# A change to a kernel

A Trainium2 kernel in raw Bass. Each change is traced through the code before it is run; then its result is given, and at the end why.

## The inputs

The reference program's inputs, by name, type and shape:

~~~text
x: float32 [12500, 48]
src: int32 [200000]
dst: int32 [200000]
edge_attr_32: float32 [200000, 32]
edge_attr_48: float32 [200000, 48]
L0_gnn_W1: float32 [128, 128]
L0_gnn_b1: float32 [128]
L0_gnn_W2: float32 [128, 48]
L0_gnn_b2: float32 [48]
L1_gnn_eps: float32 [1]
~~~

## The kernel

This version passes the check below. Parts that the changes do not touch are left out, as marked.

~~~python
from contextlib import ExitStack
import concourse.bass as bass
from concourse import mybir
F32 = mybir.dt.float32
BF16 = mybir.dt.bfloat16
I32 = mybir.dt.int32
U32 = mybir.dt.uint32
ALU = mybir.AluOpType
ACT = mybir.ActivationFunctionType
AX = mybir.AxisListType
N = 12500
D = 48
DE = 32
H = 128
E = 200000
P = 128
TILES = 4
GE = P * TILES
UNROLL = 4
WIN = 48
GROUPS = -(-E // GE)
ITERS = -(-GROUPS // UNROLL)
LAST = GROUPS - 1 - (ITERS - 1) * UNROLL
SLOTS = ITERS * UNROLL
EPAD = SLOTS * GE
HALVES = SLOTS // 2
CHUNKS = 10
CN = N // CHUNKS
CB = 10
NP = CN // CB
PAIRS = SLOTS // 2
PARTS = 3
HB = CB // 2
PIECES = 2 * CHUNKS
EARLY = CHUNKS - 1
NORM_ITER = ITERS - 1 - 2 * EARLY
ACCW = P * ITERS
XROWS = N + 1
TROWS = -(-(XROWS + P) // P) * P
NORM_EPS = 1e-5
SHARES = (range(0, CHUNKS // 2), range(CHUNKS // 2, CHUNKS))
ROUND = 1.5 * 2 ** 23
assert CHUNKS * NP * CB == N and NP <= P and ACCW >= N and ITERS <= P and CB * D <= GE and WIN + D + DE == P
assert UNROLL * GE + SLOTS * TILES + TROWS // P * D <= ACCW
def build(nc, x, xT, src_tiles, dst_tiles, dst_groups, e32, e48, w1, w2, b1, b2, eps, ident, iota, center, normed,
          src_rows, src_columns, places, earlier, spare, out):
    ctx = ExitStack()
    with ctx:
        def sb(name, shape, dt=F32):
            return ctx.enter_context(nc.sbuf_tensor(name, shape, dt))
        def pb(name, shape, dt=F32):
            return ctx.enter_context(nc.psum_tensor(name, shape, dt))
        def sem(name):
            return ctx.enter_context(nc.semaphore(name))
        def sems(name, n):
            return [sem(f"{name}{k}") for k in range(n)]
        x1_dram = nc.dram_tensor("x1_dram", (N, D), F32, kind="Internal").ap()
        table = [nc.dram_tensor(f"table{n}_dram", (TROWS, D), F32, kind="Internal").ap() for n in range(2)]
        ident_sb = sb("ident_sb", [P, P])
        iota_sb = sb("iota_sb", [P, WIN])
# ... lines 61 to 81 left out
        idx = sb("idx", [P, UNROLL, TILES], U32)
        edge = sb("edge", [P, UNROLL, TILES, P])
        e48_sb = sb("e48_sb", [P, UNROLL, TILES, D])
        x_win = sb("x_win", [D, UNROLL, WIN])
        w_edge = sb("w_edge", [P, UNROLL, H])
        edgeT = sb("edgeT", [P, 2, GE])
        hT = sb("hT", [H, 2, GE])
        pre1 = sb("pre1", [P, 2, TILES, D])
        msg = sb("msg", [P, 2, TILES, D])
        first_rows = sb("first_rows", [NP, 3, P], I32)
        src_row = sb("src_row", [NP, 2, P], I32)
        row_place = sb("row_place", [NP, P])
        places_sb = sb("places_sb", [NP, CHUNKS])
        at_place = sb("at_place", [NP, 2, CHUNKS, P], BF16)
        src_col = sb("src_col", [P, PAIRS], I32)
        col_place = sb("col_place", [P, PAIRS])
        col_rest = sb("col_rest", [P, PAIRS])
        picked = sb("picked", [P, CB, D])
        split_rest = sb("split_rest", [NP, 1, HB * D])
        acc = [sb("acc0", [P, ACCW]), sb("acc1", [P, ACCW])]
        x1_parts = (acc[0][0:NP, 0:N].rearrange("p (c n) -> p c n", c=CHUNKS)[:, :, 0:PARTS * CB * D // 2].bitcast(BF16)
                    .rearrange("p c (a n) -> p c a n", a=PARTS))
        dst_g = acc[1][0:ITERS, 0:UNROLL * GE].bitcast(I32)
        dst_t = acc[1][:, UNROLL * GE:UNROLL * GE + SLOTS * TILES].bitcast(I32)
        zero_table = acc[1][:, UNROLL * GE + SLOTS * TILES:UNROLL * GE + SLOTS * TILES + TROWS // P * D]
        staged = sb("staged", [D, CN])
        feats = sb("feats", [NP, PIECES, HB * D])
# ... lines 109 to 123 left out
        target = sb("target", [P, 1], U32)
        addend = sb("addend", [P, D])
        ps_t = [pb(f"ps_t{k}", [P, GE]) for k in range(2)]
        ps_h = [pb(f"ps_h{k}", [H, GE]) for k in range(2)]
        ps_a = pb("ps_a", [WIN, H])
        ps_m = pb("ps_m", [P, TILES, D])
        ps_s = pb("ps_s", [D, WIN])
        ps_nodes = pb("ps_nodes", [P, GE])
        ps_picked = [ps[:, 0:CB * D] for ps in ps_h]
        ps_row, ps_merged = ps_t[1][:, 0:P], ps_h[1][:, 0:D]
        s_dst_g = sem("s_dst_g")
        s_dst_t = sem("s_dst_t")
        s_ident = sem("s_ident")
        s_normed = sem("s_normed")
        s_const = sem("s_const")
        s_set = sem("s_set")
        s_table = sem("s_table")
        s_spread = sem("s_spread")
        s_wide = sem("s_wide")
        s_windows = sem("s_windows")
        s_n_wide = sem("s_n_wide")
        s_known = sem("s_known")
        s_prologue = sem("s_prologue")
        s_general = sem("s_general")
        s_passed = sem("s_passed")
        s_xT = sem("s_xT")
        s_x = sem("s_x")
        s_x1 = sem("s_x1")
        s_out = sem("s_out")
        N_CONST = 19
        def layer_sems(n):
            per_slot = {"idx": 2, "edges": 2, "window": UNROLL, "rows": UNROLL, "src_row": 2}
            counts = ("onehot", "awin", "stat", "trans", "edgeT", "pre", "h", "msgp", "sum", "msg", "seg", "acc",
                      "parts", "place", "places", "rest", "ten", "picked", "staged", "nodes",
                      "resid", "square", "var", "std", "rstd", "norm")
            return {**{w: sems(f"s{n}_{w}", k) for w, k in per_slot.items()}, **{w: sem(f"s{n}_{w}") for w in counts}}
        def general_sems(n):
            counts = ("zeroed", "table", "idx", "edges", "dst", "rows", "trans", "edgeT", "pre", "h", "msgp", "sum",
                      "msg", "row", "same", "merged", "addend", "added", "step")
            return {w: sem(f"g{n}_{w}") for w in counts}
        S0, S1 = layer_sems(0), layer_sems(1)
        G0, G1 = general_sems(0), general_sems(1)
        block = ctx.enter_context(nc.Block())
        def wait_group(eng, s, i, u, back=0):
            if isinstance(i, int) and UNROLL * i + u - back < 0:
                return
            eng.wait_ge(s, i * UNROLL + (u - back + 1))
        def wait_count(eng, s, h, per, n):
            if isinstance(h, int) and per * h + n <= 0:
                return
            eng.wait_ge(s, h * per + n)
        def peeled(eng, body, count):
            body(0)
            with eng.Fori(1, count) as i:
                body(i)
        def layer(eng, body):
            body(0, None)
            with eng.Fori(1, NORM_ITER) as i:
                body(i, None)
            with eng.Fori(0, EARLY) as c:
                for h in range(2):
                    body(c * 2 + (NORM_ITER + h), (c, h))
            body(ITERS - 1, None)
        def number(piece, after=0):
            return piece[0] * 2 + (piece[1] + after)
        def gathered(S, u):
            return TILES - 1 if S is S1 and u % 2 else TILES
        def groups_of(i):
            return range(LAST + 1 if last_iteration(i) else UNROLL)
        def first_iteration(i):
            return isinstance(i, int) and i == 0
        def last_iteration(i):
            return isinstance(i, int) and i == ITERS - 1
        def first_group(i, u):
            return first_iteration(i) and u == 0
        def last_group(i, u):
            return last_iteration(i) and u == LAST
        def by_width(eng, general, windowed):
            eng.wait_ge(s_known, 2)
            wide_groups = eng.value_load(n_wide_i[0:1, 0:1], min_val=0, max_val=SLOTS)
            with eng.If(wide_groups > 0):
                general()
            with eng.Else():
                windowed()
        def one(t, piece):
            return t[:, bass.ds(number(piece), 1)]
        def nodes_in_psum(piece):
            bank = ps_t[0] if isinstance(piece[0], int) and piece[1] else ps_nodes
            return bank[0:NP, 0:HB * D].unsqueeze(1)
        def chunks_of(nodes):
            return nodes.rearrange("p (c h) n -> p c (h n)", h=2)
        def by_chunk(sums):
            return sums[0:D, 0:N].rearrange("d (c n) -> d c n", c=CHUNKS)
        def by_node(dram):
            return dram.rearrange("(c p k) f -> p c (k f)", c=CHUNKS, p=NP)
        def store_chunk(sp, n, c):
            S, dram, nodes, done = ((S0, x1_dram, feats, s_x1), (S1, out, resid, s_out))[n]
            sp.wait_ge(S["norm"], number((c, 1), 1))
            sp.dma_start(by_node(dram)[:, bass.ds(c, 1)], chunks_of(nodes)[:, bass.ds(c, 1)]).then_inc(done, 16)
        @block.sync
        def _(sp):
            def load_idx(done, i, h, slot):
                sp.dma_start(idx[:, slot:slot + 2, :].rearrange("p g t -> p (g t)"),
                             src_tiles[:, bass.ds(i * (UNROLL * TILES) + h * 2 * TILES, 2 * TILES)]).then_inc(done, 16)
            def next_idx(S, gathered_in, i, h):
                for u in (2 * h, 2 * h + 1):
                    sp.wait_ge(S["rows"][u], gathered_in * (16 * gathered(S, u)) + 16 * gathered(S, u))
                load_idx(S["idx"][h], i, h, 2 * h)
            def load_e32(done, half, slot):
                sp.dma_start(edge[:, slot:slot + 2, :, 2 * D:P].rearrange("p g t f -> p (g t) f"),
                             e32[bass.ds(half, 1), :, :].rearrange("a p (t f) -> (a p) t f", f=DE)).then_inc(done, 16)
            def load_e48(done, half, slot):
                sp.dma_start(e48_sb[:, slot:slot + 2, :, :].rearrange("p g t f -> p (g t f)"),
                             e48[bass.ds(half, 1), :, :].rearrange("a p n -> (a p) n")).then_inc(done, 16)
            load_idx(S0["idx"][0], 0, 0, 0)
            sp.dma_start(dst_g, dst_groups).then_inc(s_dst_g, 16)
            load_idx(S0["idx"][1], 0, 1, 2)
            sp.dma_start(dst_t, dst_tiles).then_inc(s_dst_t, 16)
            def loads0(i, c):
                for u in groups_of(i):
# ... lines 244 to 249 left out
                    first = sp.value_load(base_row[0:1, bass.ds(i * UNROLL + u, 1)], min_val=0, max_val=N - WIN)
                    sp.dma_start(x_win[:, u, :], xT[:, bass.ds(first, WIN)]).then_inc(S0["window"][u], 16)
                if not last_iteration(i):
                    next_idx(S0, i, i + 1, 0)
                if c is not None:
                    store_chunk(sp, 0, c)
            def loads1(i, c):
                for h in range(2):
                    wait_group(sp, S1["sum"], i, 2 * h + 1, back=UNROLL)
                    load_e48(S1["edges"][h], i * 2 + h, 2 * h)
                    if not last_iteration(i):
                        sp.dma_start(src_row[:, h, :], src_rows[bass.ds(i * 2 + (h + 3), 1), :].to_broadcast([NP, P])).then_inc(S1["src_row"][h], 16)
                    if h == 0 and not first_iteration(i):
                        next_idx(S1, i - 1, i, 1)
                if first_iteration(i):
                    store_chunk(sp, 0, EARLY)
                if not last_iteration(i):
                    next_idx(S1, i, i + 1, 0)
                if c is not None:
                    store_chunk(sp, 1, c)
            def loads_and_stores(loads):
                with sp.Fori(1, NORM_ITER + 2) as i:
                    loads(i, None)
                with sp.Fori(0, EARLY - 1) as c:
                    loads(c * 2 + (NORM_ITER + 2), c)
                    loads(c * 2 + (NORM_ITER + 3), None)
                loads(ITERS - 1, EARLY - 1)
            def windowed():
                loads0(0, None)
                loads_and_stores(loads0)
                sp.wait_ge(S0["trans"], GROUPS)
                load_idx(S1["idx"][0], 0, 0, 0)
                load_idx(S1["idx"][1], 0, 1, 2)
                loads1(0, None)
                loads_and_stores(loads1)
                store_chunk(sp, 1, EARLY)
                sp.wait_ge(s_x1, 16 * CHUNKS)
                sp.wait_ge(s_out, 16 * CHUNKS)
            def general_layer(G, n):
                def loads(h):
                    wait_count(sp, G["added"], h, 32 * TILES, 0)
                    sp.dma_start(idx[:, 0:2, :].rearrange("p g t -> p (g t)"),
                                 src_tiles[:, bass.ds(h * 2 * TILES, 2 * TILES)]).then_inc(G["idx"], 16)
                    (load_e48 if n else load_e32)(G["edges"], h, 0)
                sp.wait_ge(G["zeroed"], 1)
                sp.dma_start(table[n].rearrange("(p r) f -> p (r f)", p=P), zero_table).then_inc(G["table"], 16)
                peeled(sp, loads, HALVES)
                sp.wait_ge(G["added"], 16 * TILES * SLOTS)
                sp.wait_ge(G["table"], 16)
                sp.dma_start(chunks_of(resid), by_node(table[n][0:N, :])).then_inc(G["table"], 16)
            def general():
                for u in range(UNROLL):
                    sp.wait_ge(S0["rows"][u], 16 * TILES)
                sp.dma_start(chunks_of(feats), by_node(x[0:N, :])).then_inc(s_x, 16)
                general_layer(G0, 0)
                for c in range(CHUNKS):
                    store_chunk(sp, 0, c)
                sp.wait_ge(s_x1, 16 * CHUNKS)
                general_layer(G1, 1)
                for c in range(CHUNKS):
                    store_chunk(sp, 1, c)
                sp.wait_ge(s_out, 16 * CHUNKS)
            by_width(sp, general, windowed)
        @block.gpsimd
        def _(pool):
            def gather(cols, rows_of, index, done):
                pool.indirect_dma_start(out=cols, out_offset=None, in_=rows_of,
                                        in_offset=bass.IndirectOffsetOnAxis(ap=index, axis=0)).then_inc(done, 16)
            def gathers(S, rows_of, read, i):
                for u in groups_of(i):
                    pool.wait_ge(S["idx"][u // 2], i * 16 + 16)
                    wait_group(pool, S[read], i, u, back=UNROLL)
                    pool.sem_inc(s_passed, 1)
                    for t in range(gathered(S, u)):
                        gather(edge[:, u, t, D:2 * D], rows_of, idx[:, u, t:t + 1], S["rows"][u])
            gathers(S0, x, "trans", 0)
            def windowed():
                def others(S, rows_of, read):
                    with pool.Fori(1, ITERS - 1) as i:
                        gathers(S, rows_of, read, i)
                    gathers(S, rows_of, read, ITERS - 1)
                others(S0, x, "trans")
                pool.wait_ge(s_x1, 16 * CHUNKS)
                gathers(S1, x1_dram, "sum", 0)
                others(S1, x1_dram, "sum")
            def general_layer(G, n):
                def steps(h):
                    for u in range(2):
                        pool.wait_ge(G["idx"], h * 16 + 16)
                        wait_count(pool, G["dst"], h, 2, u + 1)
                        pool.sem_inc(s_passed, 1)
# ... lines 341 to 352 left out
            def general():
                for u in range(UNROLL):
                    pool.wait_ge(S0["rows"][u], 16 * TILES)
                general_layer(G0, 0)
                pool.wait_ge(s_x1, 16 * CHUNKS)
                general_layer(G1, 1)
            by_width(pool, general, windowed)
        @block.scalar
        def _(act):
            act.dma_start(ident_sb[:, :], ident).then_inc(s_ident, 16)
            act.dma_start(normed_sb[:, :], normed).then_inc(s_normed, 16)
            for dst, src in ((iota_sb[:, :], iota), (w1_dst[:, :], w1[0:D, :]), (w2_sb[:, :], w2), (b1_sb[:, :], b1),
                             (places_sb[:, :], places), (src_col[:, :], src_columns),
                             (first_rows[:, 0, :], src_rows[0:1, :].to_broadcast([NP, P])),
                             (first_rows[:, 1, :], src_rows[1:2, :].to_broadcast([NP, P])),
                             (first_rows[:, 2, :], src_rows[2:3, :].to_broadcast([NP, P])),
                             (b2_sb[:, :], b2.to_broadcast([P, D])), (res_scale[:, :], eps.to_broadcast([P, 1])),
                             (center_sb[:, :], center), (w_full[:, :], w1), (earlier_sb[:, :], earlier),
                             (spare_sb[:, :], spare)):
                act.dma_start(dst, src).then_inc(s_const, 16)
            for u in range(UNROLL):
                act.dma_start(w_edge[D:P, u, :], w1[D:P, :]).then_inc(s_const, 16)
            act.dma_start(acc[0][0:D, 0:N], xT).then_inc(s_xT, 16)
            act.wait_ge(s_const, 16 * N_CONST)
            def squares(S, slot, centred):
                nc.scalar.activation(square[:, slot:slot + 1, :], centred, ACT.Square).then_inc(S["square"], 1)
            def deviations(S, c):
                act.wait_ge(S["var"], number(c, 1))
                nc.scalar.activation(one(std, c), one(var, c), ACT.Sqrt, bias=norm_eps[0:NP, :], scale=1.0 / D).then_inc(S["std"], 1)
            def squares_of_sums(n, S, c):
                act.wait_ge(S["resid" if n else "nodes"], number(c, 1))
                squares(S, c[1], one(resid, c) if n else nodes_in_psum(c))
            def norm_steps_after(n, S, i, c, u):
                if c is not None and c[1] == 0 and u == 0:
                    act.wait_ge(S["acc"], i * UNROLL)
                    nc.scalar.activation(staged[:, :].unsqueeze(1), by_chunk(acc[n])[:, bass.ds(c[0], 1), :],
                                         ACT.Copy).then_inc(S["staged"], 1)
            def steps0(i, c):
                for u in groups_of(i):
                    wait_group(act, S0["pre"], i, u, back=2)
                    wait_group(act, S0["trans"], i, u)
                    nc.scalar.activation(edgeT[:, u % 2, :], ps_t[u % 2][:, :], ACT.Copy).then_inc(S0["edgeT"], 1)
                    if c is not None and u == 2:
                        squares_of_sums(0, S0, c)
                    if c is not None and u == 3:
                        deviations(S0, c)
                    wait_group(act, S0["pre"], i, u, back=UNROLL)
                    wait_group(act, S0["awin"], i, u)
                    nc.scalar.activation(w_edge[0:WIN, u, :], ps_a[:, :], ACT.Copy).then_inc(S0["stat"], 1)
                    wait_group(act, S0["msgp"], i, u, back=2)
                    wait_group(act, S0["pre"], i, u)
                    nc.scalar.activation(hT[:, u % 2, :], ps_h[u % 2][:, :], ACT.Relu, bias=b1_sb[:, :]).then_inc(S0["h"], 1)
                    norm_steps_after(0, S0, i, c, u)
            def steps1(i, c):
                for u in groups_of(i):
                    if c is not None and u == 3:
                        squares_of_sums(1, S1, c)
                    wait_group(act, S1["seg"], i, u, back=2)
                    wait_group(act, S1["sum"], i, u)
                    nc.scalar.activation(msg[:, u % 2, :, :], pre1[:, u % 2, :, :], ACT.Relu).then_inc(S1["msg"], 1)
                    norm_steps_after(1, S1, i, c, u)
                    if c is not None and u == 3:
                        deviations(S1, c)
            def windowed():
                for n, S, steps in ((0, S0, steps0), (1, S1, steps1)):
                    layer(act, steps)
                    for h in range(2):
                        squares_of_sums(n, S, (EARLY, h))
                    for h in range(2):
                        deviations(S, (EARLY, h))
            def norm(S):
                for m in range(PIECES + 1):
                    if m < PIECES:
                        if m >= 2:
                            act.wait_ge(S["var"], m - 1)
                        act.wait_ge(S["resid"], m + 1)
                        squares(S, m % 2, one(resid, divmod(m, 2)))
                    if m >= 1:
                        deviations(S, divmod(m - 1, 2))
            def general_steps0(h):
                for u in range(2):
                    wait_count(act, G0["trans"], h, 2, u + 1)
                    nc.scalar.activation(edgeT[:, 0, :], ps_t[0][:, :], ACT.Copy).then_inc(G0["edgeT"], 1)
                    wait_count(act, G0["pre"], h, 2, u + 1)
                    nc.scalar.activation(hT[:, 0, :], ps_h[0][:, :], ACT.Relu, bias=b1_sb[:, :]).then_inc(G0["h"], 1)
            def general_steps1(h):
                for u in range(2):
                    wait_count(act, G1["sum"], h, 2, u + 1)
                    nc.scalar.activation(msg[:, 0, :, :], pre1[:, 0, :, :], ACT.Relu).then_inc(G1["msg"], 1)
            def general():
                peeled(act, general_steps0, HALVES)
                norm(S0)
                peeled(act, general_steps1, HALVES)
                norm(S1)
            act.wait_ge(s_set, 1)
            nc.scalar.activation(root_eps[:, :], norm_eps[:, :], ACT.Sqrt).then_inc(s_table, 1)
            act.wait_ge(s_table, 1)
            by_width(act, general, windowed)
        @block.tensor
        def _(pe):
# ... lines 453 to 460 left out
            def sum_messages(S, i, u, back):
                wait_group(pe, S["acc"], i, u, back=back + 1)
                wait_group(pe, S["msg"], i, u, back=back)
                v = (u - back) % UNROLL
                for t in range(TILES):
                    last = nc.tensor.matmul(ps_s[:, :], lhsT=msg[:, v % 2, t, :], rhs=edge[:, v, t, 0:WIN],
                                            start=(t == 0), stop=(t == TILES - 1))
                last.then_inc(S["seg"], 1)
            def output_layer(i, u, back):
                v = (u - back) % UNROLL
                wait_group(pe, S0["msg"], i, u, back=back + 1)
                wait_group(pe, S0["h"], i, u, back=back)
                for t in range(TILES):
                    last = nc.tensor.matmul(ps_m[:, t, :], lhsT=hT[:, v % 2, t * P:(t + 1) * P], rhs=w2_sb[:, :],
                                            start=True, stop=True)
                last.then_inc(S0["msgp"], 1)
            def steps0(i, c):
                for u in groups_of(i):
                    pe.wait_ge(S0["window"][u], i * 16 + 16)
                    wait_group(pe, S0["stat"], i, u, back=1)
                    pe.wait_ge(S0["edges"][u // 2], i * 16 + 16)
                    wait_group(pe, S0["onehot"], i, u)
                    wait_group(pe, S0["edgeT"], i, u, back=2)
                    pe.wait_ge(S0["rows"][u], i * (16 * TILES) + 16 * TILES)
                    for t in range(TILES):
                        last = nc.tensor.transpose(ps_t[u % 2][:, t * P:(t + 1) * P], edge[:, u, t, :], ident_sb[:, :])
                    last.then_inc(S0["trans"], 1)
                    nc.tensor.matmul(ps_a[:, :], lhsT=x_win[:, u, :], rhs=w1_dst[:, :], start=True, stop=True).then_inc(S0["awin"], 1)
                    if not first_group(i, u):
                        output_layer(i, u, 1)
                    wait_group(pe, S0["stat"], i, u)
                    wait_group(pe, S0["h"], i, u, back=2)
                    wait_group(pe, S0["edgeT"], i, u)
                    nc.tensor.matmul(ps_h[u % 2][:, :], lhsT=w_edge[:, u, :], rhs=edgeT[:, u % 2, :], start=True, stop=True).then_inc(S0["pre"], 1)
                    if not first_group(i, u):
                        sum_messages(S0, i, u, 1)
                    if c is not None and u == 1:
                        pe.wait_ge(S0["staged"], c[0] + 1)
                        to_nodes(S0, staged[:, :], c)
            def steps1(i, c):
                for u in groups_of(i):
                    wait_group(pe, S1["onehot"], i, u)
                    sum_messages(S1, i, u, 0)
                    if c is not None and u == 1:
                        pe.wait_ge(S1["staged"], c[0] + 1)
                        to_nodes(S1, staged[:, :], c)
                    if not last_iteration(i):
                        pick_rows(i * 2 + (u // 2 + 2), u // 2, SHARES[u % 2])
            def pick_rows(q, odd, chunks):
                if 0 in chunks:
                    pe.wait_ge(S1["places"], q + 1)
                for c in chunks:
                    for part in range(PARTS):
                        last = nc.tensor.matmul(ps_picked[odd], lhsT=at_place[:, odd, c, :], rhs=x1_parts[:, c, part, :],
                                                start=(c == 0 and part == 0), stop=(c == CHUNKS - 1 and part == PARTS - 1))
                if CHUNKS - 1 in chunks:
                    last.then_inc(S1["ten"], 1)
            def to_nodes(S, sums, c):
                for k in range(HB):
                    first = c[1] * HB + k
                    last = nc.tensor.matmul(nodes_in_psum(c)[:, 0, k * D:(k + 1) * D], lhsT=sums[:, first:first + (NP - 1) * CB + 1:CB],
                                            rhs=center_sb[:, :], start=True, stop=True)
                last.then_inc(S["nodes"], 1)
            def last_to_nodes(S, n):
                pe.wait_ge(S["acc"], GROUPS)
                for h in range(2):
                    to_nodes(S, acc[n][0:D, EARLY * CN:N], (EARLY, h))
            def windowed():
                layer(pe, steps0)
                output_layer(ITERS - 1, LAST + 1, 1)
                sum_messages(S0, ITERS - 1, LAST + 1, 1)
                last_to_nodes(S0, 0)
                pe.wait_ge(S0["parts"], 4 * PIECES)
                pick_rows(0, 0, range(CHUNKS))
                pick_rows(1, 1, range(CHUNKS))
                layer(pe, steps1)
                last_to_nodes(S1, 1)
            def merge_tiles(G, h, u):
                for t in range(TILES):
                    n = u * TILES + t
                    wait_count(pe, G["dst"], h, 2, u + 1)
                    wait_count(pe, G["same"], h, 2 * TILES, n)
                    nc.tensor.transpose(ps_row, dst_f[:, t:t + 1].to_broadcast([P, P]), ident_sb[:, :]).then_inc(G["row"], 1)
                    wait_count(pe, G["addend"], h, 2 * TILES, n)
                    wait_count(pe, G["msg"], h, 2, u + 1)
                    wait_count(pe, G["same"], h, 2 * TILES, n + 1)
                    nc.tensor.matmul(ps_merged, lhsT=same[:, :], rhs=msg[:, 0, t, :], start=True, stop=True).then_inc(G["merged"], 1)
            def general_steps0(h):
                for u in range(2):
                    pe.wait_ge(G0["edges"], h * 16 + 16)
                    wait_count(pe, G0["rows"], h, 64 * TILES, (u + 1) * 32 * TILES)
                    for t in range(TILES):
                        last = nc.tensor.transpose(ps_t[0][:, t * P:(t + 1) * P], edge[:, u, t, :], ident_sb[:, :])
                    last.then_inc(G0["trans"], 1)
                    wait_count(pe, G0["edgeT"], h, 2, u + 1)
                    nc.tensor.matmul(ps_h[0][:, :], lhsT=w_full[:, :], rhs=edgeT[:, 0, :], start=True, stop=True).then_inc(G0["pre"], 1)
                    wait_count(pe, G0["h"], h, 2, u + 1)
                    for t in range(TILES):
# ... lines 559 to 561 left out
            def general_steps1(h):
                for u in range(2):
                    merge_tiles(G1, h, u)
            def general():
                pe.wait_ge(s_known, 2)
                peeled(pe, general_steps0, HALVES)
                peeled(pe, general_steps1, HALVES)
            by_width(pe, general, windowed)
        @block.vector
        def _(dve):
            def linked(s):
                count = [0]
                def link(ins):
                    count[0] += 1
                    ins.then_inc(s, 1)
                    dve.wait_ge(s, count[0])
                return link
            link = linked(s_prologue)
# ... lines 580 to 588 left out
            nc.vector.tensor_tensor(spread[:, :, :], ident_sb[0:ITERS, 0:ITERS].unsqueeze(2).to_broadcast([ITERS, ITERS, UNROLL]),
                                    base[:, :].unsqueeze(1).to_broadcast([ITERS, ITERS, UNROLL]), ALU.mult).then_inc(s_spread, 1)
            dve.wait_ge(s_normed, 16)
            nc.vector.tensor_scalar(late[:, :], base[:, :], normed_sb[:, :], None, ALU.is_lt)
            link(nc.vector.tensor_reduce(high[:, :], by_group, AX.X, ALU.max))
            link(nc.vector.tensor_tensor(high[:, :], high[:, :], base[:, :], ALU.subtract))
            nc.vector.scalar_tensor_tensor(wide[:, :], high[:, :], float(WIN), late[:, :], ALU.is_ge, ALU.max).then_inc(s_wide, 1)
            dve.wait_ge(s_windows, 1)
            nc.vector.tensor_copy(base_row[:, :], ps_t[0][0:1, 0:SLOTS]).then_inc(s_known, 1)
            dve.wait_ge(s_n_wide, 1)
            link(nc.vector.tensor_reduce(n_wide[:, :], ps_t[1][0:1, 0:UNROLL], AX.X, ALU.add))
            nc.vector.tensor_copy(n_wide_i[:, :], n_wide[:, :]).then_inc(s_known, 1)
            dve.wait_ge(s_dst_t, 16)
            link(nc.vector.tensor_tensor(rel[:, :, :], dst_t.rearrange("p (g t) -> p g t", t=TILES),
                                         ps_t[0][:, 0:SLOTS].unsqueeze(2).to_broadcast([P, SLOTS, TILES]), ALU.subtract))
            dve.wait_ge(s_const, 16 * N_CONST)
            link(nc.vector.tensor_scalar(res_scale[:, :], res_scale[:, :], 2.0, None, ALU.add))
            def onehot(S, i, u, ahead=0):
                wait_group(dve, S["seg"], i, u, back=UNROLL - ahead)
                for t in range(TILES):
                    last = nc.vector.tensor_scalar(edge[:, (u + ahead) % UNROLL, t, 0:WIN], iota_sb[:, :],
                                                   rel[:, bass.ds(i * UNROLL + u + ahead, 1), t], None, ALU.is_equal)
                last.then_inc(S["onehot"], 1)
            def accumulate(S, n, i, u, back):
                first = dve.value_load(base_row[0:1, bass.ds(i * UNROLL + (u - back), 1)], min_val=0, max_val=N - WIN)
                wait_group(dve, S["acc"], i, u, back=back + 1)
                wait_group(dve, S["seg"], i, u, back=back)
                nc.vector.tensor_tensor(acc[n][0:D, bass.ds(first, WIN)], acc[n][0:D, bass.ds(first, WIN)], ps_s[:, :], ALU.add).then_inc(S["acc"], 1)
            def add_b2(done, slot):
                nc.vector.tensor_tensor(msg[:, slot, :, :], ps_m[:, :, :], b2_sb[:, :].unsqueeze(1).to_broadcast([P, TILES, D]),
                                        ALU.add).then_inc(done, 1)
            def offset_messages(i, u, back):
                wait_group(dve, S0["seg"], i, u, back=back + 2)
                wait_group(dve, S0["msgp"], i, u, back=back)
                add_b2(S0["msg"], (u - back) % 2)
            def steps0(i, c):
                nc.vector.tensor_copy(acc[1][0:D, bass.ds(i * P, P)], zeros[:, :])
                for u in groups_of(i):
                    if not last_group(i, u):
                        onehot(S0, i, u, ahead=1)
                    if not first_group(i, u):
                        offset_messages(i, u, 1)
                    norm_steps(S0, c, u, in_psum, feats)
                    if not first_group(i, u):
                        accumulate(S0, 0, i, u, 1)
            def tenths(ins, place, done, count):
                nc.vector.tensor_scalar(place, ins, 1.0 / CB, 0.5 / CB - 0.5, ALU.mult, ALU.add).then_inc(done, 1)
                dve.wait_ge(done, count)
                nc.vector.tensor_scalar(place, place, ROUND, None, ALU.add).then_inc(done, 1)
                dve.wait_ge(done, count + 1)
            def find_rests():
                done = S1["rest"]
                tenths(src_col[:, :], col_place[:, :], done, 1)
                nc.vector.tensor_scalar(col_rest[:, :], col_place[:, :], -ROUND, -float(CB), ALU.add, ALU.mult).then_inc(done, 1)
                dve.wait_ge(done, 3)
                nc.vector.tensor_tensor(col_rest[:, :], col_rest[:, :], src_col[:, :], ALU.add).then_inc(done, 1)
                dve.wait_ge(done, 4)
            def find_places(q, odd, row):
                if not isinstance(q, int) or q >= 2:
                    dve.wait_ge(S1["ten"], q - 1)
                tenths(row, row_place[:, :], S1["place"], q * 2 + 1)
                nc.vector.tensor_tensor(at_place[:, odd, :, :], row_place[:, :].unsqueeze(1).to_broadcast([NP, CHUNKS, P]),
                                        places_sb[:, :].unsqueeze(2).to_broadcast([NP, CHUNKS, P]), ALU.is_equal).then_inc(S1["places"], 1)
            def select_rows(q, odd, u):
                dve.wait_ge(S1["ten"], q + 1)
                nc.vector.scalar_tensor_tensor(picked[:, :, :], iota_sb[:, 0:CB].unsqueeze(2).to_broadcast([P, CB, D]),
                                               col_rest[:, bass.ds(q, 1)], ps_picked[odd].rearrange("p (k f) -> p k f", f=D),
                                               ALU.is_equal, ALU.mult).then_inc(S1["picked"], 1)
                dve.wait_ge(S1["picked"], q * 2 + 1)
                nc.vector.tensor_reduce(edge[:, u, TILES - 1, D:2 * D], picked[:, :, :].rearrange("p k f -> p f k"), AX.X,
                                        ALU.add).then_inc(S1["picked"], 1)
            def steps1(i, c):
                for u in groups_of(i):
                    if not last_group(i, u):
                        onehot(S1, i, u, ahead=1)
                    if u % 2 == 0 and u + 1 in groups_of(i):
                        select_rows(i * 2 + u // 2, u // 2, u + 1)
                    if u % 2 and not last_iteration(i):
                        dve.wait_ge(S1["src_row"][u // 2], i * 16 + 16)
                        find_places(i * 2 + (u // 2 + 3), (u // 2 + 1) % 2, src_row[:, u // 2, :])
                    if u % 2:
                        dve.wait_ge(S1["picked"], i * 4 + (2 * (u // 2) + 2))
                    wait_group(dve, S1["msg"], i, u, back=2)
                    dve.wait_ge(S1["edges"][u // 2], i * 16 + 16)
                    dve.wait_ge(S1["rows"][u], i * (16 * gathered(S1, u)) + 16 * gathered(S1, u))
                    nc.vector.tensor_tensor(pre1[:, u % 2, :, :], edge[:, u, :, D:2 * D], e48_sb[:, u, :, :], ALU.add).then_inc(S1["sum"], 1)
                    if not first_group(i, u):
                        accumulate(S1, 1, i, u, 1)
                    norm_steps(S1, c, u, in_resid, resid)
            def as_nodes(t):
                return t.rearrange("p c (k f) -> p (c k) f", f=D)
            def flat(t):
                return t.rearrange("p c k -> p (c k)")
            def over_features(t):
                return flat(t).unsqueeze(2).to_broadcast([NP, HB, D])
            def add_residual(S, c):
                dve.wait_ge(S["nodes"], number(c, 1))
                nc.vector.scalar_tensor_tensor(one(resid, c), one(feats, c), res_scale[0:NP, :], nodes_in_psum(c),
                                               ALU.mult, ALU.add).then_inc(S["resid"], 1)
            def sum_squares(S, c):
                dve.wait_ge(S["square"], number(c, 1))
                nc.vector.tensor_reduce(flat(one(var, c)), as_nodes(square[:, c[1]:c[1] + 1, :]), AX.X, ALU.add).then_inc(S["var"], 1)
            def divide(S, c, centred, nodes):
                dve.wait_ge(S["std"], number(c, 1))
                nc.vector.reciprocal(one(rstd, c), one(std, c)).then_inc(S["rstd"], 1)
                dve.wait_ge(S["rstd"], number(c, 1))
                nc.vector.tensor_tensor(as_nodes(one(nodes, c)), centred, over_features(one(rstd, c)), ALU.mult).then_inc(S["norm"], 1)
            def in_psum(c):
                return as_nodes(nodes_in_psum(c))
            def in_resid(c):
                return as_nodes(one(resid, c))
            def split(c):
                x1, rest, done = one(feats, c), split_rest[:, :, :], S0["parts"]
                part = [x1_parts[:, bass.ds(c[0], 1), a, c[1] * HB * D:(c[1] + 1) * HB * D] for a in range(PARTS)]
                dve.wait_ge(S0["norm"], number(c, 1))
                nc.vector.tensor_scalar(part[0], x1, 0.0, None, ALU.add).then_inc(done, 1)
                dve.wait_ge(done, number(c) * 4 + 1)
                nc.vector.tensor_tensor(rest, x1, part[0], ALU.subtract).then_inc(done, 1)
                dve.wait_ge(done, number(c) * 4 + 2)
                nc.vector.tensor_scalar(part[1], rest, 0.0, None, ALU.add).then_inc(done, 1)
                dve.wait_ge(done, number(c) * 4 + 3)
                nc.vector.tensor_tensor(part[2], rest, part[1], ALU.subtract).then_inc(done, 1)
            def norm_steps(S, c, u, centred, nodes):
                if c is not None and u == 2 and S is S1:
                    add_residual(S, c)
                if c is not None and u == (2 if S is S0 else 3):
                    sum_squares(S, c)
                if c is not None and u == 3:
                    divide(S, c, centred(c), nodes)
                    if nodes is feats:
                        split(c)
            def windowed():
                onehot(S0, 0, 0)
                dve.wait_ge(s_xT, 16)
                layer(dve, steps0)
                offset_messages(ITERS - 1, LAST + 1, 1)
                accumulate(S0, 0, ITERS - 1, LAST + 1, 1)
                onehot(S1, 0, 0)
                for h in range(2):
                    sum_squares(S0, (EARLY, h))
                for h in range(2):
                    divide(S0, (EARLY, h), in_psum((EARLY, h)), feats)
                find_places(0, 0, first_rows[:, 0, :])
                for h in range(2):
                    split((EARLY, h))
                find_places(1, 1, first_rows[:, 1, :])
                find_rests()
                find_places(2, 0, first_rows[:, 2, :])
                layer(dve, steps1)
                accumulate(S1, 1, ITERS - 1, LAST + 1, 1)
                dve.wait_ge(S1["ten"], PAIRS)
                dve.wait_ge(S1["places"], PAIRS + 1)
                for h in range(2):
                    add_residual(S1, (EARLY, h))
                for h in range(2):
                    sum_squares(S1, (EARLY, h))
                for h in range(2):
                    divide(S1, (EARLY, h), in_resid((EARLY, h)), resid)
            def general_layer(G, S, n, link):
                per_half = [0]
                def steps(h):
                    count = [0]
                    def step(ins):
                        count[0] += 1
                        ins.then_inc(G["step"], 1)
                        wait_count(dve, G["step"], h, per_half[0], count[0])
                    for u in range(2):
                        dst_of = dst_t[:, bass.ds(h * (2 * TILES) + u * TILES, TILES)]
                        if n == 0:
                            step(nc.vector.tensor_scalar(dst_idx[:, :], dst_of, 0.0, None, ALU.add))
                        nc.vector.tensor_scalar(dst_f[:, :], dst_of, 0.0, None, ALU.add).then_inc(G["dst"], 1)
                        if n == 0:
                            wait_count(dve, G["msgp"], h, 2, u + 1)
                            add_b2(G["msg"], 0)
                        else:
                            dve.wait_ge(G["edges"], h * 16 + 16)
                            wait_count(dve, G["rows"], h, 32 * TILES, (u + 1) * 16 * TILES)
                            nc.vector.tensor_tensor(pre1[:, 0, :, :], edge[:, u, :, D:2 * D], e48_sb[:, u, :, :], ALU.add).then_inc(G["sum"], 1)
                        for t in range(TILES):
# ... lines 768 to 781 left out
                def center(c):
                    r, f, m = one(resid, c), one(feats, c), one(mean, c)
                    if n == 0:
                        link(nc.vector.tensor_tensor(r, r, f, ALU.add))
                    else:
                        link(nc.vector.scalar_tensor_tensor(r, f, res_scale[0:NP, :], r, ALU.mult, ALU.add))
                    link(nc.vector.tensor_reduce(flat(m), as_nodes(r), AX.X, ALU.add))
                    link(nc.vector.tensor_scalar(m, m, 1.0 / D, None, ALU.mult))
                    nc.vector.tensor_tensor(as_nodes(r), as_nodes(r), over_features(m), ALU.subtract).then_inc(S["resid"], 1)
# ... lines 791 to 800 left out
            def general():
                link = linked(s_general)
                dve.wait_ge(s_x, 16)
                dve.wait_ge(s_xT, 16)
                general_layer(G0, S0, 0, link)
                dve.wait_ge(s_x1, 16 * CHUNKS)
                general_layer(G1, S1, 1, link)
            by_width(dve, general, windowed)
def kernel(**inputs):
# ... lines 810 to 814 left out
    def padded_rows(a, rows, fill):
        out = np.full((rows,) + a.shape[1:], fill, a.dtype)
        out[:a.shape[0]] = a
        return out
    def by_halves(a):
        f = a.shape[1]
        a = padded_rows(a, EPAD, 0).reshape(HALVES, 2, P, TILES * f)
        return np.ascontiguousarray(a.transpose(0, 2, 1, 3)).reshape(HALVES, P, 2 * TILES * f)
    def by_tiles(a, fill):
        a = padded_rows(a, EPAD, fill).reshape(SLOTS, P, TILES)
        return np.ascontiguousarray(a.transpose(1, 0, 2)).reshape(P, SLOTS * TILES)
    picked_src = np.ascontiguousarray(by_tiles(src, 0).reshape(P, PAIRS, 2, TILES)[:, :, 1, TILES - 1])
    arrays = {
# ... lines 828 to 840 left out
        "iota": np.tile(np.arange(WIN, dtype=np.float32), (P, 1)),
# ... lines 842 to 850 left out
    args = [nc.dram_tensor(k, a.shape, mybir.dt.from_np(a.dtype), kind="ExternalInput").ap() for k, a in arrays.items()]
    out = nc.dram_tensor("out", (N, D), F32, kind="ExternalOutput").ap()
# ... lines 853 to 855 left out
~~~

## The check

Each version is built for the chip and then run in the instruction-level simulator with its race detector on. The run must end, and the outputs must be finite and agree with the reference within bounds. A version can fail by a data race, a semaphore race, a deadlock, NaN or inf, wrong values, a read of memory that it has not written, or a refusal by the build. The simulator fills memory that was never written with NaN and refuses most reads of bytes that still belong to an earlier tile.

## Change 1, to the kernel above

~~~diff
--- before.py
+++ after.py
@@ -88,15 +88,13 @@
         hT = sb("hT", [H, 2, GE])
         pre1 = sb("pre1", [P, 2, TILES, D])
         msg = sb("msg", [P, 2, TILES, D])
-        first_rows = sb("first_rows", [NP, 3, P], I32)
-        src_row = sb("src_row", [NP, 2, P], I32)
-        row_place = sb("row_place", [NP, P])
         places_sb = sb("places_sb", [NP, CHUNKS])
         at_place = sb("at_place", [NP, 2, CHUNKS, P], BF16)
         src_col = sb("src_col", [P, PAIRS], I32)
-        col_place = sb("col_place", [P, PAIRS])
+        col_place = sb("col_place", [P, PAIRS + 1])
         col_rest = sb("col_rest", [P, PAIRS])
-        picked = sb("picked", [P, CB, D])
+        place_col = sb("place_col", [P, 2])
+        picked = sb("picked", [P, D, CB])
         split_rest = sb("split_rest", [NP, 1, HB * D])
         acc = [sb("acc0", [P, ACCW]), sb("acc1", [P, ACCW])]
         x1_parts = (acc[0][0:NP, 0:N].rearrange("p (c n) -> p c n", c=CHUNKS)[:, :, 0:PARTS * CB * D // 2].bitcast(BF16)
@@ -130,6 +128,7 @@
         ps_s = pb("ps_s", [D, WIN])
         ps_nodes = pb("ps_nodes", [P, GE])
         ps_picked = [ps[:, 0:CB * D] for ps in ps_h]
+        ps_place = [ps_t[1][0:NP, 0:P], ps_m[0:NP, :, :].rearrange("p t f -> p (t f)")[:, 0:P]]
         ps_row, ps_merged = ps_t[1][:, 0:P], ps_h[1][:, 0:D]
         s_dst_g = sem("s_dst_g")
         s_dst_t = sem("s_dst_t")
@@ -150,11 +149,11 @@
         s_x = sem("s_x")
         s_x1 = sem("s_x1")
         s_out = sem("s_out")
-        N_CONST = 19
+        N_CONST = 16
         def layer_sems(n):
-            per_slot = {"idx": 2, "edges": 2, "window": UNROLL, "rows": UNROLL, "src_row": 2}
+            per_slot = {"idx": 2, "edges": 2, "window": UNROLL, "rows": UNROLL}
             counts = ("onehot", "awin", "stat", "trans", "edgeT", "pre", "h", "msgp", "sum", "msg", "seg", "acc",
-                      "parts", "place", "places", "rest", "ten", "picked", "staged", "nodes",
+                      "parts", "column", "row", "places", "ten", "picked", "staged", "nodes",
                       "resid", "square", "var", "std", "rstd", "norm")
             return {**{w: sems(f"s{n}_{w}", k) for w, k in per_slot.items()}, **{w: sem(f"s{n}_{w}") for w in counts}}
         def general_sems(n):
@@ -257,8 +256,6 @@
                 for h in range(2):
                     wait_group(sp, S1["sum"], i, 2 * h + 1, back=UNROLL)
                     load_e48(S1["edges"][h], i * 2 + h, 2 * h)
-                    if not last_iteration(i):
-                        sp.dma_start(src_row[:, h, :], src_rows[bass.ds(i * 2 + (h + 3), 1), :].to_broadcast([NP, P])).then_inc(S1["src_row"][h], 16)
                     if h == 0 and not first_iteration(i):
                         next_idx(S1, i - 1, i, 1)
                 if first_iteration(i):
@@ -363,9 +360,6 @@
             act.dma_start(normed_sb[:, :], normed).then_inc(s_normed, 16)
             for dst, src in ((iota_sb[:, :], iota), (w1_dst[:, :], w1[0:D, :]), (w2_sb[:, :], w2), (b1_sb[:, :], b1),
                              (places_sb[:, :], places), (src_col[:, :], src_columns),
-                             (first_rows[:, 0, :], src_rows[0:1, :].to_broadcast([NP, P])),
-                             (first_rows[:, 1, :], src_rows[1:2, :].to_broadcast([NP, P])),
-                             (first_rows[:, 2, :], src_rows[2:3, :].to_broadcast([NP, P])),
                              (b2_sb[:, :], b2.to_broadcast([P, D])), (res_scale[:, :], eps.to_broadcast([P, 1])),
                              (center_sb[:, :], center), (w_full[:, :], w1), (earlier_sb[:, :], earlier),
                              (spare_sb[:, :], spare)):
@@ -403,8 +397,14 @@
                     wait_group(act, S0["pre"], i, u)
                     nc.scalar.activation(hT[:, u % 2, :], ps_h[u % 2][:, :], ACT.Relu, bias=b1_sb[:, :]).then_inc(S0["h"], 1)
                     norm_steps_after(0, S0, i, c, u)
+            def place_column(q, odd):
+                if not isinstance(q, int) or q >= 2:
+                    act.wait_ge(S1["row"], q - 1)
+                nc.scalar.activation(place_col[:, odd:odd + 1], col_place[:, bass.ds(q, 1)], ACT.Copy).then_inc(S1["column"], 1)
             def steps1(i, c):
                 for u in groups_of(i):
+                    if u % 2 == 0 and not last_iteration(i):
+                        place_column(i * 2 + (u // 2 + 3), (u // 2 + 1) % 2)
                     if c is not None and u == 3:
                         squares_of_sums(1, S1, c)
                     wait_group(act, S1["seg"], i, u, back=2)
@@ -420,6 +420,9 @@
                         squares_of_sums(n, S, (EARLY, h))
                     for h in range(2):
                         deviations(S, (EARLY, h))
+                    if n == 0:
+                        for q in range(3):
+                            place_column(q, q % 2)
             def norm(S):
                 for m in range(PIECES + 1):
                     if m < PIECES:
@@ -505,7 +508,14 @@
                         pe.wait_ge(S1["staged"], c[0] + 1)
                         to_nodes(S1, staged[:, :], c)
                     if not last_iteration(i):
+                        if u % 2 == 0:
+                            place_row(i * 2 + (u // 2 + 3), (u // 2 + 1) % 2)
                         pick_rows(i * 2 + (u // 2 + 2), u // 2, SHARES[u % 2])
+            def place_row(q, odd):
+                if not isinstance(q, int) or q >= 2:
+                    pe.wait_ge(S1["places"], q - 1)
+                pe.wait_ge(S1["column"], q + 1)
+                nc.tensor.transpose(ps_place[odd], place_col[:, odd:odd + 1].to_broadcast([P, NP]), ident_sb[:, :]).then_inc(S1["row"], 1)
             def pick_rows(q, odd, chunks):
                 if 0 in chunks:
                     pe.wait_ge(S1["places"], q + 1)
@@ -530,8 +540,11 @@
                 output_layer(ITERS - 1, LAST + 1, 1)
                 sum_messages(S0, ITERS - 1, LAST + 1, 1)
                 last_to_nodes(S0, 0)
+                place_row(0, 0)
+                place_row(1, 1)
                 pe.wait_ge(S0["parts"], 4 * PIECES)
                 pick_rows(0, 0, range(CHUNKS))
+                place_row(2, 0)
                 pick_rows(1, 1, range(CHUNKS))
                 layer(pe, steps1)
                 last_to_nodes(S1, 1)
@@ -603,6 +616,12 @@
                                          ps_t[0][:, 0:SLOTS].unsqueeze(2).to_broadcast([P, SLOTS, TILES]), ALU.subtract))
             dve.wait_ge(s_const, 16 * N_CONST)
             link(nc.vector.tensor_scalar(res_scale[:, :], res_scale[:, :], 2.0, None, ALU.add))
+            places = col_place[:, 0:PAIRS]
+            link(nc.vector.memset(col_place[:, :], 0.0))
+            link(nc.vector.tensor_scalar(places, src_col[:, :], 1.0 / CB, 0.5 / CB - 0.5, ALU.mult, ALU.add))
+            link(nc.vector.tensor_scalar(places, places, ROUND, None, ALU.add))
+            link(nc.vector.tensor_scalar(col_rest[:, :], places, -ROUND, -float(CB), ALU.add, ALU.mult))
+            link(nc.vector.tensor_tensor(col_rest[:, :], col_rest[:, :], src_col[:, :], ALU.add))
             def onehot(S, i, u, ahead=0):
                 wait_group(dve, S["seg"], i, u, back=UNROLL - ahead)
                 for t in range(TILES):
@@ -631,32 +650,20 @@
                     norm_steps(S0, c, u, in_psum, feats)
                     if not first_group(i, u):
                         accumulate(S0, 0, i, u, 1)
-            def tenths(ins, place, done, count):
-                nc.vector.tensor_scalar(place, ins, 1.0 / CB, 0.5 / CB - 0.5, ALU.mult, ALU.add).then_inc(done, 1)
-                dve.wait_ge(done, count)
-                nc.vector.tensor_scalar(place, place, ROUND, None, ALU.add).then_inc(done, 1)
-                dve.wait_ge(done, count + 1)
-            def find_rests():
-                done = S1["rest"]
-                tenths(src_col[:, :], col_place[:, :], done, 1)
-                nc.vector.tensor_scalar(col_rest[:, :], col_place[:, :], -ROUND, -float(CB), ALU.add, ALU.mult).then_inc(done, 1)
-                dve.wait_ge(done, 3)
-                nc.vector.tensor_tensor(col_rest[:, :], col_rest[:, :], src_col[:, :], ALU.add).then_inc(done, 1)
-                dve.wait_ge(done, 4)
-            def find_places(q, odd, row):
+            def find_places(q, odd):
                 if not isinstance(q, int) or q >= 2:
                     dve.wait_ge(S1["ten"], q - 1)
-                tenths(row, row_place[:, :], S1["place"], q * 2 + 1)
-                nc.vector.tensor_tensor(at_place[:, odd, :, :], row_place[:, :].unsqueeze(1).to_broadcast([NP, CHUNKS, P]),
+                dve.wait_ge(S1["row"], q + 1)
+                nc.vector.tensor_tensor(at_place[:, odd, :, :], ps_place[odd].unsqueeze(1).to_broadcast([NP, CHUNKS, P]),
                                         places_sb[:, :].unsqueeze(2).to_broadcast([NP, CHUNKS, P]), ALU.is_equal).then_inc(S1["places"], 1)
             def select_rows(q, odd, u):
                 dve.wait_ge(S1["ten"], q + 1)
-                nc.vector.scalar_tensor_tensor(picked[:, :, :], iota_sb[:, 0:CB].unsqueeze(2).to_broadcast([P, CB, D]),
+                nc.vector.scalar_tensor_tensor(picked[:, :, :].rearrange("p f k -> p k f"),
+                                               iota_sb[:, 0:CB].unsqueeze(2).to_broadcast([P, CB, D]),
                                                col_rest[:, bass.ds(q, 1)], ps_picked[odd].rearrange("p (k f) -> p k f", f=D),
                                                ALU.is_equal, ALU.mult).then_inc(S1["picked"], 1)
                 dve.wait_ge(S1["picked"], q * 2 + 1)
-                nc.vector.tensor_reduce(edge[:, u, TILES - 1, D:2 * D], picked[:, :, :].rearrange("p k f -> p f k"), AX.X,
-                                        ALU.add).then_inc(S1["picked"], 1)
+                nc.vector.tensor_reduce(edge[:, u, TILES - 1, D:2 * D], picked[:, :, :], AX.X, ALU.add).then_inc(S1["picked"], 1)
             def steps1(i, c):
                 for u in groups_of(i):
                     if not last_group(i, u):
@@ -664,8 +671,7 @@
                     if u % 2 == 0 and u + 1 in groups_of(i):
                         select_rows(i * 2 + u // 2, u // 2, u + 1)
                     if u % 2 and not last_iteration(i):
-                        dve.wait_ge(S1["src_row"][u // 2], i * 16 + 16)
-                        find_places(i * 2 + (u // 2 + 3), (u // 2 + 1) % 2, src_row[:, u // 2, :])
+                        find_places(i * 2 + (u // 2 + 3), (u // 2 + 1) % 2)
                     if u % 2:
                         dve.wait_ge(S1["picked"], i * 4 + (2 * (u // 2) + 2))
                     wait_group(dve, S1["msg"], i, u, back=2)
@@ -728,12 +734,11 @@
                     sum_squares(S0, (EARLY, h))
                 for h in range(2):
                     divide(S0, (EARLY, h), in_psum((EARLY, h)), feats)
-                find_places(0, 0, first_rows[:, 0, :])
+                find_places(0, 0)
                 for h in range(2):
                     split((EARLY, h))
-                find_places(1, 1, first_rows[:, 1, :])
-                find_rests()
-                find_places(2, 0, first_rows[:, 2, :])
+                find_places(1, 1)
+                find_places(2, 0)
                 layer(dve, steps1)
                 accumulate(S1, 1, ITERS - 1, LAST + 1, 1)
                 dve.wait_ge(S1["ten"], PAIRS)
~~~

### Trace

1. Hunks in order.
- SBUF: `first_rows`, `src_row`, `row_place` go; `col_place` becomes [P, PAIRS+1]; new `place_col` [P,2]; `picked` becomes [P,D,CB].
- PSUM: new `ps_place` = `ps_t[1][0:NP,0:P]` and the first 128 columns of `ps_m[0:NP]`.
- `N_CONST` 19→16; semaphores `src_row`, `place`, `rest` go, `column`, `row` come.
- SP: the `src_row` DMA in `loads1` goes.
- ACT: three `first_rows` DMAs go.
- ACT: new `place_column` (reads `col_place`, writes `place_col`, waits `row`, increments `column`), called at even u of `steps1`.
- ACT: `place_column(0..2)` after the layer-0 tail.
- PE: `place_row` (transpose into `ps_place`, waits `places`, `column`, increments `row`) in `steps1`.
- PE: `place_row` 0, 1, 2 in `windowed`.
- DVE prologue: memset and four linked ops write `col_place`, `col_rest`.
- DVE: `tenths`, `find_rests` go; `find_places` reads `ps_place`; `select_rows` changes the layout of `picked`.
- DVE: `src_row` wait goes; calls in `steps1` and `windowed` adapted.

2. Constants. GROUPS=391, ITERS=98, LAST=2, SLOTS=392, PAIRS=196, NP=125, PIECES=20, EARLY=9. `s_const`: the list keeps 12 DMAs, plus 4 for `w_edge`, 16 in all. `N_CONST = 16` agrees. The removed SP DMA carried no wait; its reader wait on `src_row` goes with it.

3. Legality and size. `ps_m` is 4·48=192 columns wide, so 128 fit. The transpose input is [128,125] by broadcast, the output [125,128] fp32; `merge_tiles` uses a broadcast column as transpose input in the same form, and the shape stays inside 128 partitions and one bank. `find_places` takes one PSUM input and one SBUF input; the Trainium skill, PSUM — Partial Sum Buffer, allows VectorE one tensor input from PSUM. SBUF shrinks by about 3 KiB per partition; no PSUM tensor is added.

4. Is `col_place` written before ACT reads it? The prologue comes after `dve.wait_ge(s_const, ...)`, so `src_col` has landed. Each op is linked, so DVE has waited for its completion. ACT's first read follows `deviations(S0,(EARLY,1))`, which waits `S0["var"]` ≥ 20, incremented by DVE far later. The largest q is 96·2+4=196, column PAIRS, written by the memset. Ordered and initialised.

5. Counts. ACT: q=0,1,2, then for i=0..96 q=2i+3 (slot 1) and 2i+4 (slot 0). PE and DVE use the same q and slots, slot = q%2 throughout. Totals: `column`=`row`=`places`=197. The final `dve.wait_ge(S1["places"], PAIRS + 1)` asks 197. `ten`: 2+194=196=PAIRS. All meet.

6. Reuse of `place_col[q%2]`. ACT waits `row` ≥ q−1, which means transposes 0..q−2 are complete; q−2 was the last reader of that slot. PE waits `column` ≥ q+1 before it reads. At q=2: `row` ≥ 1; q=196: `row` ≥ 195. Closed in both directions.

7. Reuse of `ps_place[q%2]`. PE waits `places` ≥ q−1, so `find_places(q−2)` has finished reading. DVE waits `row` ≥ q+1. At q=3: `places` ≥ 2 covers `find_places(1)` on `ps_m`. The two slots lie in different tensors, and `at_place` reuse still rests on `ten` ≥ q−1 and `places` ≥ q+1.

8. Do earlier users of these banks conflict with the first writes? `ps_t[1]`: last read by ACT's `edgeT` copy of group 389 (i=97, u=1). PE waits `S0["edgeT"]` for that group before its `ps_h` matmul, and `place_row(0,0)` comes later. `ps_m`: last read by `add_b2` of group 390; `sum_messages(S0, ITERS-1, LAST+1, 1)` waits `S0["msg"]` ≥ 388+3=391, before `place_row(1,1)`. In layer 1, `ps_t[1]` and `ps_m` have no other printed user: `nodes_in_psum` uses `ps_t[0]` or `ps_nodes`. The prologue read of `ps_t[1]` for `n_wide` is linked and precedes `s_known`. Lines 453–460 are left out.

9. Deadlock at the layer change? ACT: squares, deviations (need DVE `sum_squares`), then columns 0 and 1 with no wait. PE: `last_to_nodes`, `place_row(0)`, `place_row(1)`, then `parts` ≥ 80. DVE: `divide` twice, `find_places(0)` waits `row` ≥ 1; PE supplies it, since `column` 1 depends only on work DVE did before. Splits follow, `parts` reaches 80. `find_places(1)` needs `row` 2, present. PE `pick_rows(0)` needs `places` 1, gives `ten`=1. `place_row(2)` needs `places` 1 and `column` 3; ACT needs `row` 1. `find_places(2)` needs `ten` 1, `row` 3. `pick_rows(1)` needs `places` 2. Everything advances.

10. Deadlock in `steps1`, i=0. ACT u=0: `place_column(3)` needs `row` ≥ 2, met; then it waits `sum` group 0. DVE u=0: `select_rows(0)` needs `ten` 1; `sum` 0 follows. PE u=0: `sum_messages` 0, `place_row(3)` needs `places` 2, `column` 4; `pick_rows(2)` needs `places` 3. DVE u=1: `find_places(3)` needs `ten` 2 and `row` 4; PE gave `row` 4 after needing `msg` 0, `onehot` 0, `places` 2 and `column` 4, all from before. ACT u=2: `place_column(4)` needs `row` 3. PE u=2: `sum_messages` 2, `place_row(4)` needs `places` 3, `pick_rows(3)` needs `places` 4 from DVE u=1. DVE u=3: `find_places(4)` needs `ten` 3 (PE u=1) and `row` 5 (PE u=2, which needs `msg` 2 from DVE `sum` 2, already issued, and `acc` of group 1, issued at DVE u=2). No cycle.

11. Middle and last trips. i=50, u=0: ACT q=103 needs `row` 102, given at i=49 u=0 and before ACT's own later waits; PE needs `places` 102 (q=101, DVE i=49 u=1). In norm iterations PE u=1 waits `staged`, which ACT issues at u=0 after its column; the column wait is already met there. i=96: q=195, 196; `find_places(196)` needs `ten` 195 from pick 194 at u=1. i=97 makes no new calls and `select_rows(194)` needs `ten` 195. The run ends.

12. Overwrite of `ps_picked[q%2]` against `select_rows`. `pick_rows(q)` waits `places` ≥ q+1. For q=2 (i=0,u=0), `find_places(2)` ran before `select_rows(0)`, so that wait does not cover it. PE's `sum_messages` 0 waits `msg` 0, behind `sum` 0, which DVE issues after the `picked` ≥ 1 wait that follows the PSUM read. That chain is untouched by the diff and orders it.

13. Did the removed `tenths` waits order `at_place` or `picked`? They ordered `row_place` only. `picked` keeps its waits `q*2+1` and, at odd u, `i*4+2*(u//2)+2`, which precedes the next write.

14. Values. `src_columns` is [P,PAIRS]; the transpose puts `col_place[p,q]` in column p of every partition, which is what the broadcast row gave, provided `src_rows` was its transpose; those `kernel` lines are left out. Values near 1.5·2^23 plus at most 1249 are exact in fp32 through an ACT Copy and an fp32 transpose. `picked` is written through "p f k -> p k f" and reduced over the innermost k: the same sum. Column 196 is zero, matches nothing and is never picked.

15. Weighing. No fault was met on any schedule. The riskiest new access is the PE write into `ps_m` and `ps_t[1]` as `ps_place`; `S0["msg"]` ≥ 391, the `edgeT` wait, and `pe.wait_ge(S1["places"], q - 1)` close it. The forecast is a pass.

Verdict before the run: it passes the check (chance of passing: 80 in 100).

### Result

The version passed the check. It also gave the right result on a Trainium2 chip.

## Why change 1 passed

A near version failed with a data race:

~~~text
PsumBankConflict: PSUM bank conflict (core 0): DVE READ(ps_t1) and the earlier PE WRITE(ps_t1) both use PSUM bank 1, partitions 0-31, and nothing orders them: the earlier instruction is PE instruction #5578 and engine DVE is only synchronized with PE instructions through #5577.
Prior Instruction I-3432 :  PE Matmult wait:S[s1_column]>=2 out=[dt.float32@ps_t1_set+128:[[512, 125], [1, 128]]] in=[dt.float32@ident_sb_set:[[128, 128], [1, 128]], dt.float32@place_col_set+1:[[2, 128], [0, 125]]] start_tensor_calc=True stop_tensor_calc=True is_transpose=True tile_size=(128, 128) tile_position=(0, 0)  update:S[s1_row]++1
[cut]
~~~

From that version to this one:

~~~diff
--- before.py
+++ after.py
@@ -129,5 +129,5 @@
         ps_nodes = pb("ps_nodes", [P, GE])
         ps_picked = [ps[:, 0:CB * D] for ps in ps_h]
-        ps_place = [ps_t[1][0:NP, k * P:(k + 1) * P] for k in range(2)]
+        ps_place = [ps_t[1][0:NP, 0:P], ps_m[0:NP, :, :].rearrange("p t f -> p (t f)")[:, 0:P]]
         ps_row, ps_merged = ps_t[1][:, 0:P], ps_h[1][:, 0:D]
         s_dst_g = sem("s_dst_g")
~~~

The most fragile place is `ps_place`, the two PSUM slots that PE fills by transpose in `place_row` while DVE reads the other slot in `find_places`. The waits are per slot: `pe.wait_ge(S1["places"], q - 1)` covers only the readers up to `find_places(q - 2)`, the last one of the same slot, and `dve.wait_ge(S1["row"], q + 1)` covers only transposes up to q. Nothing orders `find_places(0, 0)` against `place_row(1, 1)`: DVE waits for `row` ≥ 1, and PE issues the second transpose after `column` ≥ 2 alone.

The Trainium skill, PSUM — Partial Sum Buffer, states that two engines on one bank and quadrant at once collide even on disjoint columns, raising an error with wrong reads. The message applies the same rule. The near version put both slots in `ps_t[1]`, columns 0:128 and 128:256, one bank. I-3432 is `place_row(1, 1)` (`s1_column`>=2, `ps_t1_set+128`); the DVE read is likely `find_places(0, 0)`, synchronized only through #5577.

The line `ps_place = [ps_t[1][0:NP, 0:P], ps_m[...][:, 0:P]]` moves slot 1 into `ps_m`, a separate PSUM tensor, so the unordered pair no longer meets in `ps_t1`'s bank; the pass and the chip result agree with that. `ps_m` is free by then: PE waited for `S0["msg"]` ≥ 391 in `sum_messages` before `place_row(1, 1)`. The near version on a chip is not run.

The trace in hindsight. Step 7 decided it by noting that the slots "lie in different tensors", but it never named the unordered cross-slot pair or the bank rule; step 15 credits only waits, while the `ps_m` placement closes this risk.

Step 11's counts hold on a recount: `row` 102 and `places` 102 both come from q=101, which is i=49. Step 13 is false where it says that the removed `tenths` waits "ordered `row_place` only": `find_rests` also called `tenths` on `col_place`, so there they ordered `col_place` too. The linked prologue operations now order `col_place`, so the verdict does not change.

Step 8 rested partly on the left-out PE lines; step 14 assumed `src_rows` is the transpose of `src_columns`. The run without a race report settles the first for the path it executed; the correct outputs settle the exactness of the ACT copy and transpose, and the second only together with the pass of the version before, since this version no longer reads `src_rows`.

To carry over. When a change double-buffers a PSUM result between PE and a reading engine with per-slot waits, check that the two slots lie in different banks or different quadrants, or that another wait orders the two, since per-slot waits alone leave the write of one slot unordered with the read of the other and disjoint columns of one bank and quadrant still collide.
